# A change to a kernel

A Trainium2 kernel in raw Bass. Each change is traced through the code before it is run; then its result is given, and at the end why.

## The inputs

The reference program's inputs, by name, type and shape:

~~~text
L0_attn_x: float32 [4, 512, 256]
L0_attn_W_xproj: float32 [96, 256]
L0_attn_W_dt: float32 [256, 64]
L0_attn_b_dt: float32 [256]
L0_attn_A_log: float32 [256, 16]
L0_attn_D_param: float32 [256]
L0_ffn_gate_w: float32 [16, 256]
L0_ffn_expert_gate_up: float32 [16, 352, 256]
L0_ffn_expert_down: float32 [16, 256, 176]
L0_ffn_shared_gate_up: float32 [1408, 256]
L0_ffn_shared_down: float32 [256, 704]
L0_ffn_shared_gate_vec: float32 [1, 256]
L1_attn_in_proj_w: float32 [1344, 256]
L1_attn_conv_w: float32 [768, 4]
L1_attn_conv_b: float32 [768]
L1_attn_dt_bias: float32 [64]
L1_attn_A_log: float32 [64]
L1_attn_D: float32 [64]
L1_attn_norm_w: float32 [512]
L1_attn_out_proj_w: float32 [256, 512]
L1_ffn_gate_w: float32 [16, 256]
L1_ffn_w1: bfloat16 [16, 176, 256]
L1_ffn_w2: bfloat16 [16, 256, 176]
L1_ffn_w3: bfloat16 [16, 176, 256]
L1_ffn_sw1: bfloat16 [352, 256]
L1_ffn_sw2: bfloat16 [256, 352]
L1_ffn_sw3: bfloat16 [352, 256]
~~~

## The kernel

This version passes the check below. Parts that the changes do not touch are left out, as marked.

~~~python
from contextlib import ExitStack
import numpy as np
import concourse.bass as bass
from concourse import mybir
F32 = mybir.dt.float32
BF16 = mybir.dt.bfloat16
F16 = mybir.dt.float16
I32 = mybir.dt.int32
U32 = mybir.dt.uint32
ALU = mybir.AluOpType
ACT = mybir.ActivationFunctionType
X = mybir.AxisListType.X
P = 128
NB, L, D = 4, 512, 256
T = NB * L
TT = T // P
KD = D // P
E = 16
FI = 176
# ... lines 20 to 28 left out
NT0, NT1 = tiles_of(K0), tiles_of(K1)
MAXT = NT0 + AHEAD
# ... lines 31 to 34 left out
class Tally:
    def __init__(self, sem):
        self.sem, self.n, self.base = sem, 0, 0
    def done(self, ins):
        ins.then_inc(self.sem, 1)
        self.n += 1
        return self.now
    @property
    def now(self):
        return self.base + self.n
    def enter(self, i, per):
        self.start, self.per = self.n, per
        self.base, self.n = self.start + i * per, 0
    def leave(self, count):
        assert self.n == self.per, (self.n, self.per)
        self.base, self.n = 0, self.start + count * self.per
def build(nc, a, out):
    with ExitStack() as ctx:
        _program(nc, a, out, ctx)
def _program(nc, a, out, ctx):
    def sem(name):
# ... lines 56 to 61 stand in the diff
    before = sb("before", [P, P])
    iota = sb("iota", [P, P])
    iota128 = sb("iota128", [P, E])
    token_id = sb("token_id", [P, TT])
    not_first = sb("not_first", [P, E, TT])
    x0 = sb("x0", [P, TT, D])
    xnT = sb("xnT", [P, KD, T])
    stats = sb("stats", [P, TT, 6])
    ln = sb("ln", [P, 6, TT])
    token_i = sb("token_i", [P, MAXT], I32)
    to_i = sb("to_i", [P, MAXT], I32)
    slot_w = sb("slot_w", [P, 5])
    past_end = sb("past_end", [P, 1])
    expert_i = sb("expert_i", [P, MAXT], I32)
    xg = sb("xg", [P, 5, D + E])
    xgT = sb("xgT", [P, 2, KD, P])
    act_t = sb("act_t", [P, 2, FI])
# ... lines 79 to 84 stand in the diff
    gu1_f = nc.dram_tensor("gu1_f", (E, D, 2 * FI), F32).ap()
    down1_f = nc.dram_tensor("down1_f", (E, FI, D), F32).ap()
    w_cast, cleared = sem("w_cast"), sem("cleared")
    consts_ready = sem("consts_ready")
    x_loaded = sem("x_loaded")
    out_stored = sem("out_stored")
    vec, sca, poo = Tally(sem("vec")), Tally(sem("sca")), Tally(sem("poo"))
    waits_apart = sem("waits_apart")
    def apart(eng):
        eng.sem_inc(waits_apart, 1)
    once = {n: sem(n) for n in ("rms_in", "rms_out", "score_in", "score_out", "mask_ready", "onehots", "tokens")}
    class Layer:
        def __init__(self, l):
            self.rms_in, self.rms_out, self.xn_rows = once["rms_in"], once["rms_out"], sem(f"xn_rows{l}")
# ... lines 99 to 111 left out
            self.hT_ready, self.y_full, self.y_ready = sem(f"hT_ready{l}"), sem(f"y_full{l}"), sem(f"y_ready{l}")
# ... lines 113 to 118 left out
    ly = [Layer(0), Layer(1)]
    def shared_done(l):
        return NB * 4 + SH_BANKS[l]
    def layernorm_vector(v, l, xn):
        s = ly[l]
# ... lines 124 to 146 left out
        for t in range(TT):
            nc.vector.tensor_scalar(xn[:, t, :], x0[:, t, :], mean[:, t:t + 1], r[:, t:t + 1],
                                    ALU.subtract, ALU.mult).then_inc(s.xn_rows, 1)
    def layernorm_scalar(act, l):
        s = ly[l]
# ... lines 152 to 159 left out
    def layernorm_tensor(pe, l, xn):
        s = ly[l]
        if l == 0:
            pe.wait_ge(consts_ready, 1)
        for g in range(KD * TT // 4):
            k, q = g % KD, g // KD
            pe.wait_ge(s.xn_rows, 4 * q + 4)
# ... lines 167 to 171 left out
    def layernorm_sync(sp, l, xn):
        s = ly[l]
        sp.wait_ge(s.xn_rows, TT)
        sp.dma_start(xn_d[l].rearrange("(t p) d -> p t d", p=P)[:, :, 0:D], xn[:, :, :]).then_inc(s.xn_stored, 16)
    def clear_sums(sp):
        sp.wait_ge(consts_ready, 1)
        for to in (sum1_d, sum0_d[1]):
            sp.dma_start(to.rearrange("(t p) d -> p t d", p=P), yo[:, 0:1, :].to_broadcast([P, TT + 1, D])).then_inc(cleared, 16)
        sp.dma_start(sum0_d[0][T:, :], yo[:, 0, :]).then_inc(cleared, 16)
    def combine_store(sp, l, m):
        sp.wait_ge(ly[l].combined, 1)
        sp.wait_ge(ly[l].xn_stored, 16)
        sp.dma_start(xn_d[l].rearrange("(t p) d -> p t d", p=P)[:, :, D:], m["combine"]).then_inc(ly[l].xn_stored, 16)
    def route_tensor(pe, l, K, wr, nr, m):
        s = ly[l]
        NT = (NT0, NT1)[l] + AHEAD
# ... lines 188 to 206 left out
    def route_logits_tensor(pe, l, wr):
        s = ly[l]
# ... lines 209 to 216 left out
    def route_by_token_tensor(pe, l, m):
        s = ly[l]
# ... lines 219 to 222 left out
    def route_ranks_tensor(pe, l, m):
        s = ly[l]
# ... lines 225 to 228 left out
    def route_tokens_tensor(pe, l, K, m):
        s = ly[l]
        NT = (NT0, NT1)[l] + AHEAD
# ... lines 232 to 236 left out
    def route_scalar(act, l, m):
        s = ly[l]
        act.wait_ge(s.score_in, l + 1)
        nc.scalar.activation(m["score"], m["score"], ACT.Exp, scale=(1.0, -1.0)[l]).then_inc(s.score_out, 1)
    def route_rows_of_logits_vector(v, l, m):
        s = ly[l]
        v.wait_ge(s.logits, 1)
        nc.vector.tensor_copy(m["wide"], bank[:, 6, :]).then_inc(s.logits, 1)
    def route_scores_vector(v, l, nr, m):
        s = ly[l]
# ... lines 247 to 251 left out
        if l == 0:
            vec.done(nc.vector.tensor_reduce(m["mx"], logits[:, :, 0:E], X, ALU.max))
            v.wait_ge(vec.sem, vec.now)
            nc.vector.tensor_tensor(score, logits[:, :, 0:E], m["mx"].unsqueeze(2).to_broadcast([P, TT, E]),
# ... lines 256 to 258 left out
    def route_top_vector(v, l, m):
        s = ly[l]
# ... lines 261 to 278 left out
    def route_mask_vector(v, l, K, m):
        s = ly[l]
        score, chosen = m["score"], m["chosen"]
        v.wait_ge(vec.sem, vec.now)
        vec.done(nc.vector.tensor_tensor(score, score, m["mx"].unsqueeze(2).to_broadcast([P, TT, E]), ALU.mult))
        flat = chosen.rearrange("p t k e -> p (t k) e")
        vec.done(nc.vector.tensor_tensor(flat, m["idx"].rearrange("p t k -> p (t k)").unsqueeze(2).to_broadcast([P, TT * K, E]),
                                         iota[:, None, 0:E].to_broadcast([P, TT * K, E]), ALU.is_equal))
# ... lines 287 to 291 left out
    def route_count_vector(v, l, m):
        s = ly[l]
# ... lines 294 to 300 left out
        vec.done(nc.vector.tensor_tensor(m["cmp"], incl[:, :, TT - 1:TT].to_broadcast([P, E, E]),
                                         iota128[:, None, :].to_broadcast([P, E, E]), ALU.is_gt))
# ... lines 303 to 309 left out
    def route_tiles_vector(v, l, m):
        NT = (NT0, NT1)[l] + AHEAD
        pos = m["pos"]
        v.wait_ge(vec.sem, vec.now)
        vec.done(nc.vector.tensor_tensor(m["q_cmp"], m["tile_end"].unsqueeze(1).to_broadcast([P, NT, E]),
                                         iota[:, 0:NT, None].to_broadcast([P, NT, E]), ALU.is_le))
        vec.done(nc.vector.scalar_tensor_tensor(pos, m["ntile"].unsqueeze(2).to_broadcast([P, E, TT]), float(P), pos,
# ... lines 317 to 319 left out
    def route_slots_vector(v, l, K, m):
        NT = (NT0, NT1)[l] + AHEAD
# ... lines 322 to 339 left out
    def route_rows_vector(v, l, K, m, n0, n1):
        v.wait_ge(vec.sem, vec.now)
        n = n1 - n0
        vec.done(nc.vector.tensor_tensor(m["row_1h"][:, n0:n1, :], m["row_f"][:, n0:n1].unsqueeze(2).to_broadcast([P, n, P]),
                                         iota[:, None, :].to_broadcast([P, n, P]), ALU.is_equal))
    def route_tile_rows_vector(v, l, K, m, n0, n1):
        NT = (NT0, NT1)[l] + AHEAD
        v.wait_ge(vec.sem, vec.now)
        n = n1 - n0
        vec.done(nc.vector.tensor_tensor(m["tile_1h"][:, n0:n1, :], m["tile_f"][:, n0:n1].unsqueeze(2).to_broadcast([P, n, NT]),
                                         iota[:, None, 0:NT].to_broadcast([P, n, NT]), ALU.is_equal))
    def route_token_rows_vector(v, l, K, m, t0, t1):
        s = ly[l]
        NT = (NT0, NT1)[l] + AHEAD
        v.wait_ge(vec.sem, vec.now)
        by_token = m["tile_1h"].rearrange("p (t k) q -> p t (k q)", k=K)[:, t0:t1, :]
        last = nc.vector.tensor_tensor(by_token, by_token, token_id[:, t0:t1, None].to_broadcast([P, t1 - t0, K * NT]), ALU.mult)
        if t1 == TT:
            vec.done(last)
            v.wait_ge(vec.sem, vec.now)
            v.sem_inc(s.onehots, 1)
        else:
            vec.done(last)
    def route_index_vector(v, l, m):
        s = ly[l]
        NT = (NT0, NT1)[l] + AHEAD
# ... lines 366 to 370 left out
    def route_vector(v, l, K, nr, m):
        s = ly[l]
        NT = (NT0, NT1)[l] + AHEAD
# ... lines 374 to 377 left out
        if l == 0:
            vec.done(nc.vector.tensor_reduce(m["mx"], logits[:, :, 0:E], X, ALU.max))
            v.wait_ge(vec.sem, vec.now)
            nc.vector.tensor_tensor(score, logits[:, :, 0:E], m["mx"].unsqueeze(2).to_broadcast([P, TT, E]),
# ... lines 382 to 400 left out
        vec.done(nc.vector.tensor_tensor(score, score, m["mx"].unsqueeze(2).to_broadcast([P, TT, E]), ALU.mult))
        chosen = m["chosen"]
        flat = chosen.rearrange("p t k e -> p (t k) e")
        vec.done(nc.vector.tensor_tensor(flat, idx.rearrange("p t k -> p (t k)").unsqueeze(2).to_broadcast([P, TT * K, E]),
                                         iota[:, None, 0:E].to_broadcast([P, TT * K, E]), ALU.is_equal))
# ... lines 406 to 417 left out
        vec.done(nc.vector.tensor_tensor(m["cmp"], incl[:, :, TT - 1:TT].to_broadcast([P, E, E]),
                                         iota128[:, None, :].to_broadcast([P, E, E]), ALU.is_gt))
# ... lines 420 to 426 left out
        vec.done(nc.vector.tensor_tensor(m["q_cmp"], m["tile_end"].unsqueeze(1).to_broadcast([P, NT, E]),
                                         iota[:, 0:NT, None].to_broadcast([P, NT, E]), ALU.is_le))
        v.wait_ge(vec.sem, vec.now)
        vec.done(nc.vector.tensor_reduce(m["q_sum"], m["q_cmp"], X, ALU.add))
        vec.done(nc.vector.scalar_tensor_tensor(pos, m["ntile"].unsqueeze(2).to_broadcast([P, E, TT]), float(P), pos,
# ... lines 432 to 452 left out
        vec.done(nc.vector.tensor_tensor(m["row_1h"], m["row_f"].unsqueeze(2).to_broadcast([P, n, P]),
                                         iota[:, None, :].to_broadcast([P, n, P]), ALU.is_equal))
        vec.done(nc.vector.tensor_tensor(m["tile_1h"], m["tile_f"].unsqueeze(2).to_broadcast([P, n, NT]),
                                         iota[:, None, 0:NT].to_broadcast([P, n, NT]), ALU.is_equal))
        v.wait_ge(vec.sem, vec.now)
        by_token = m["tile_1h"].rearrange("p (t k) q -> p t (k q)", k=K)
        nc.vector.tensor_tensor(by_token, by_token,
                                token_id[:, :, None].to_broadcast([P, TT, K * NT]), ALU.mult).then_inc(s.onehots, 1)
# ... lines 461 to 465 left out
    def route_memory(scr, l, K, nr):
        NT = (NT0, NT1)[l] + AHEAD
# ... lines 468 to 498 left out
    def shared_tensor(pe, l, F, sg, su, sd, shT):
        s = ly[l]
# ... lines 501 to 520 left out
    def shared_scalar(act, l, F, th, beside=None):
        s = ly[l]
# ... lines 523 to 534 left out
    def shared_vector(v, l, F, th, shT, scale, beside=None):
        s = ly[l]
# ... lines 537 to 561 left out
    def shared_up_tensor(pe, l, F, sg, su, n):
        s = ly[l]
# ... lines 564 to 571 left out
    def shared_down_tensor(pe, l, F, sd, shT, c, j):
        s = ly[l]
# ... lines 574 to 581 left out
    def shared_tanh(act, l, th, n):
        s = ly[l]
# ... lines 584 to 586 left out
    def shared_silu(v, l, th, shT, n):
        s = ly[l]
# ... lines 589 to 594 left out
    def shared_add(v, l, scale, c, j):
        s = ly[l]
# ... lines 597 to 604 left out
    UN = N0 * 4
    with ExitStack() as c0:
# ... lines 607 to 637 left out
        after = M0 + m0["words"]
        assert TT * D <= M0 and after + TT * E <= (KD * 2 * FI + 2 * D) * E
# ... lines 640 to 642 left out
        s = ly[0]
# ... lines 644 to 650 left out
        hc_ready, y_added = sem("hc_ready"), [sem(f"y_added{bp}") for bp in range(2)]
# ... lines 652 to 672 left out
        def side_scalar(act, n):
# ... lines 674 to 676 left out
            elif n >= 2 * NB:
                c, hf = divmod(n - 2 * NB, 2)
                at = slice(c * 512, (c + 1) * 512)
# ... lines 680 to 683 left out
        def side_vector(v, n):
            if NB <= n < 2 * NB:
                at = slice((n - NB) * 512, (n - NB + 1) * 512)
# ... lines 687 to 698 left out
            elif n >= 2 * NB:
                c, hf = divmod(n - 2 * NB, 2)
                at = slice(c * 512, (c + 1) * 512)
# ... lines 702 to 738 left out
        def phase0_scalar(act):
# ... lines 740 to 755 left out
            for bp in range(2):
                for hf in range(2):
                    at = slice(bp * LB, (bp + 1) * LB)
                    nc.scalar.activation(dx[:, hf, at], dx[:, hf, at], ACT.Ln, bias=1.0).then_inc(z_log, 1)
        def phase0_vector(v):
# ... lines 761 to 804 left out
            for j in range(4):
                bp, hf = divmod(j, 2)
                at = slice(bp * LB, (bp + 1) * LB)
# ... lines 808 to 814 left out
        TICKS0 = UN * UNIT
        assert TICKS0 >= TILE * (NT0 + 2)
# ... lines 817 to 819 left out
        def unit_views(u):
            n, bp, hf = u // 4, u // 2 % 2, u % 2
            return n, hf, slice(bp * LB, (bp + 1) * LB)
# ... lines 823 to 826 left out
        def rows_product(pe, row, first, pair, full):
            bp = pair % 2
            for f in range(2):
                at = slice(bp * LB + f * 512, bp * LB + f * 512 + 512)
                last = nc.tensor.matmul(bank[:, first + f, :], pick[:, row:row + 1].to_broadcast([96, P]), parts[:, at],
# ... lines 832 to 837 left out
        def c_product(pe, pair):
            if pair:
                pe.wait_ge(hc_ready, 2 * pair)
# ... lines 841 to 854 left out
        def hid_transposes(pe, q):
            pe.wait_ge(s.hid_ready, q + 1)
            if q:
                pe.wait_ge(s.y_ready, q)
# ... lines 859 to 867 left out
        def layer0_tensor(pe):
# ... lines 869 to 872 left out
            for t in range(TICKS0):
                q, part = divmod(t, TILE)
                pair = (t + 1) // (2 * UNIT)
                if t % (2 * UNIT) == 2 * UNIT - 1 and pair < UN // 2:
                    b_product(pe, pair)
                if part == 1 and q < NT0:
                    hid_transposes(pe, q)
                if part == 1 and q + 2 < NT0:
# ... lines 881 to 883 left out
                if part == 0 and q + 1 < NT0:
                    gate_up(pe, q + 1)
                if part == 2 and q < NT0:
# ... lines 887 to 899 left out
        def gate_tanh(act, q):
            act.wait_ge(s.gu_full, q + 1)
            nc.scalar.activation(act_t[:, q % 2, :], bank[:, GB + q % 2, 0:FI], ACT.Tanh, scale=0.5).then_inc(s.tanh_ready, 1)
# ... lines 903 to 905 left out
        def y_copy(act, q):
            act.wait_ge(s.y_full, q + 1)
            if q > 4:
                act.wait_ge(s.added[(q - 5) % 2], 16 * ((q - 5) // 2 + 1))
            nc.scalar.activation(yo[:, q % 5, :], bank[:, HY, 0:D], ACT.Copy, scale=slot_w[:, q % 5:q % 5 + 1]).then_inc(s.y_ready, 1)
        def layer0_scalar(act):
            act.wait_ge(neg_a, 2)
            act.wait_ge(cleared, 48)
            act.wait_ge(delta_ready, 1)
            decay(act, 0)
            act.wait_ge(s.sh_out, NB * 4)
            for hf in range(2):
                nc.scalar.activation(y[:, :, hf, :], xnT[:, hf, :].rearrange("p (b t) -> p b t", t=LB), ACT.Copy, scale=d_par[:, hf:hf + 1]).then_inc(y_init, 1)
# ... lines 919 to 924 stand in the diff
                q, part = divmod(t, TILE)
                if part == 0 and q + 1 < NT0:
                    gate_tanh(act, q + 1)
                if part == 1 and q < NT0:
                    hT_copy(act, q)
                if part == 1 and q + 2 < NT0:
                    xT_copy(act, q + 2)
                if part == 2 and q < NT0:
                    y_copy(act, q)
                if t % UNIT == 0 and t // UNIT + 1 < UN:
                    decay(act, t // UNIT + 1)
        def silu(v, q):
            v.wait_ge(s.tanh_ready, q + 1)
            first = vec.done(nc.vector.scalar_tensor_tensor(act_t[:, q % 2, :], act_t[:, q % 2, :], 1.0, bank[:, GB + q % 2, 0:FI], ALU.add, ALU.mult))
            v.wait_ge(vec.sem, first)
            nc.vector.scalar_tensor_tensor(hid[:, q % 2, :], act_t[:, q % 2, :], 0.5, bank[:, GB + q % 2, FI:2 * FI],
# ... lines 941 to 943 left out
        def layer0_vector(v):
            for t in range(TICKS0):
# ... lines 946 to 948 left out
                if part == 2 and q + 1 < NT0:
# ... lines 950 to 966 left out
                if t % UNIT == 2:
                    v.wait_ge(c_full, pair + 1)
                    v.wait_ge(da_free, u + 1)
                    nc.vector.tensor_tensor(h, h, both(CROW), ALU.mult).then_inc(hc_ready, 1)
        def add_scan(pool, pair):
            pool.wait_ge(hc_ready, 2 * pair + 2)
# ... lines 973 to 976 left out
        def scatter_add(pool, q):
            pool.wait_ge(s.y_ready, q + 1)
# ... lines 979 to 987 left out
        def layer0_pool(pool):
# ... lines 989 to 995 left out
            for t in range(TICKS0 + 1):
# ... lines 997 to 999 left out
                if part == 0 and q + 6 < NT0:
                    gather(pool, q + 6)
                if part == 2 and 1 <= q <= NT0:
# ... lines 1003 to 1006 left out
        def sums0_load(sp):
            for k in range(2):
                sp.wait_ge(s.added[k], 16 * (NT0 // 2))
            for b in range(NB):
                rows = slice(4 * b, 4 * b + 4)
                for to, src in zip((odd_sum, x0), sum0_d[::-1]):
                    sp.dma_start(to[:, rows, :], src[b * L:(b + 1) * L, :].rearrange("(t p) d -> p t d", p=P)).then_inc(x_back[b], 16)
        def scan_out_tensor(pe):
            pe.wait_ge(s.y_ready, NT0)
            for t in range(TT):
                if t % 8 == 0:
                    pe.wait_ge(y_added[t // 8], 16 * (UN // 4))
# ... lines 1019 to 1022 left out
                nc.tensor.matmul(bank[:, XB + t % 4, 0:D], ident[:, :], odd_sum[:, t, :], start=True, stop=False)
                for hf in range(2):
                    last = nc.tensor.matmul(bank[:, XB + t % 4, hf * P:(hf + 1) * P], y[:, t // 8, hf, t % 8 * P:(t % 8 + 1) * P], ident[:, :],
                                            start=False, stop=(hf == 1))
                last.then_inc(yT_full, 1)
        def scan_out_vector(v):
            for t in range(TT):
                v.wait_ge(yT_full, t + 1)
                if t % 4 == 0:
                    v.wait_ge(x_back[t // 4], 32)
                nc.vector.tensor_tensor(x0[:, t, :], bank[:, XB + t % 4, 0:D], x0[:, t, :], ALU.add).then_inc(yT_free, 1)
                if t:
                    v.wait_ge(yT_free, t)
# ... lines 1036 to 1042 stand in the diff
    HP = HEADS // 2
    CH = L // Q
    PAIRS = CH // 2
    WF, WR = KD * 2 * FI + 2 * D, 3
    with ExitStack() as c1a, ExitStack() as c1:
        q1 = ly[1]
        w_in = sb("w_in", [P, KD, DI + C1], F32, c1)
        w_dt1 = sb("w_dt1", [P, KD, 2, HP], F32, c1)
        w_out = sb("w_out", [P, G1, D], F32, c1)
        norm_w = sb("norm_w", [P, G1], F32, c1)
        d_head = sb("d_head", [P, G1], F32, c1)
        conv_w = sb("conv_w", [P, C1 // P, 4], F32, c1)
        conv_b = sb("conv_b", [P, C1 // P], F32, c1)
        dt_b = sb("dt_b", [P, 2], F32, c1)
        a1 = sb("a1", [P, 2], F32, c1)
        SEG = Q + 24 + 6
        seg_l = sb("seg_l", [SEG, 2, G1, P], BF16, c1)
        xpad = sb("xpad", [P, 2, 3 + L], F32, c1)
        crow = sb("crow", [SEG, 2, HP, Q], BF16, c1)
        xq = sb("xq", [P, 2, HP // 2, 3, 2, HD], F32, c1)
        xd = sb("xd", [P, 2, HP, HD], F32, c1)
        w_dt_raw = xd[:, :, :, :].rearrange("p a n d -> p (a n d)")[:, 0:KD * 6 * HP].rearrange("p (k n) -> p k n", k=KD)
# ... lines 1065 to 1074 left out
        hg = areaD[:, 2048:4096].rearrange("p (g t) -> p g t", g=G1)
# ... lines 1076 to 1079 left out
        assert TT * D + m1["words"] + TT * E <= 11776
# ... lines 1081 to 1088 left out
        restart = sb("restart", [P, L], F32, c1a)
# ... lines 1090 to 1092 left out
        xb = sb("xb", [P, 2, G1, L], F32, c1)
        xB = sb("xB", [P, 2, CH, 2, Q], F32, c1)
        xC = sb("xC", [P, 2, L], F32, c1)
        gz_odd = sb("gz_odd", [P, G1, L], F32, c1)
        gz = (areaD[:, 4096:6144].rearrange("p (g t) -> p g t", g=G1), gz_odd)
        sq = sb("sq", [P, G1, P], F32, c1)
        sq_sum = sb("sq_sum", [P, P], F32, c1)
        ob = sb("ob", [P, PAIRS, D + 2], F32, c1)
        dw = sb("dw", [P, 2, CH, NB, HP], F32, c1)
        ecn = sb("ecn", [P, PAIRS, NB, HP, 2], F32, c1)
        dec = sb("dec", [P, 2, CH, HEADS], F32, c1)
        S = sb("S", [P, 2, DI], F32, c1)
        gb = sb("gb", [P, 2, Q + P], F32, c1)
        ys = sb("ys", [P, DI], F32, c1)
        rows1 = [z.rearrange("p (t d) -> p t d", d=D) for z in (xb[:, 0, 0:2, :].rearrange("p g t -> p (g t)"), xb[:, 0, 2:4, :].rearrange("p g t -> p (g t)"),
                                                                areaD[:, 4096:5120], areaD[:, 5120:6144])]
        rs = sb("rs", [P, 4, PAIRS], F32, c1)
        def hk(z):
            return z.rearrange("p h (k t) -> p h k t", t=Q)
        cp_d = nc.dram_tensor("cp_d", (3, CH, NB * HP, 2 * Q), BF16).ap()
        dec_d = nc.dram_tensor("dec_d", (NB, CH, HP, 2), F32).ap()
# ... lines 1114 to 1119 stand in the diff
        heads_stored, dw_taken = sem("heads_stored"), sem("dw_taken")
        conv_sum, conv_tanh, conv_out, gate_done = (sem(n) for n in ("conv_sum", "conv_tanh", "conv_out", "gate_done"))
        xt_full, xt_used, st_full, s_ready, yo_full, m_ready, m_used = (
            sem(n) for n in ("xt_full", "xt_used", "st_full", "s_ready", "yo_full", "m_ready", "m_used"))
        y_tok, yt_full, y_read, hg_ready, sq_ready, ssq_in, ssq_out, x_done = (
            sem(n) for n in ("y_tok", "yt_full", "y_read", "hg_ready", "sq_ready", "ssq_in", "ssq_out", "x_done"))
        sq_summed = sem("sq_summed")
        crow_in = [sem(f"crow_in{k}") for k in range(2)]
        dec_in = [sem(f"dec_in{k}") for k in range(2)]
        ring_full = [sem(f"ring_full{k}") for k in range(2)]
        ring_free = [sem(f"ring_free{k}") for k in range(2)]
        w_in_slot = [sem(f"w_in_slot{k}") for k in range(WR)]
        rows_in = [sem(f"rows_in{b}") for b in range(NB)]
        ST, XT, CS, YB, EB = 2, 5, 3, 4, 6
        SH = HP * HD
        st_sum = bank[:, ST:CS + 1, 0:SH].rearrange("p h (n d) -> p h n d", d=HD)
        CONV_ORDER = (4, 5, 0, 1, 2, 3)
        NPROJ = len(CONV_ORDER) + G1
# ... lines 1138 to 1140 left out
        for n in range(CHUNKS + 1):
# ... lines 1142 to 1144 left out
            for g in range(G1):
                if n < CHUNKS:
                    PIECES.append((b, "seg", step, g))
                if b + 1 < NB and (step * G1 + g) % 3 == 1 and (step * G1 + g) // 3 < NPROJ:
                    PIECES.append((b + 1, "proj", (step * G1 + g) // 3))
# ... lines 1150 to 1167 left out
        def group(b, step, g):
            return (b * CH + step) * G1 + g
        def proj_at(n, g, late):
            b, step = divmod(n, CH)
            m, left = divmod(step * G1 + g - 1 - late, 3)
# ... lines 1173 to 1175 left out
        def parts_at(n, g):
            return parts_of(NPROJ + n * G1 + g)
# ... lines 1178 to 1181 left out
        def expert_tensor(pe, n):
            q, part = divmod(n, 3)
            if part == 0 and q < NT1:
                eb = EB + q % 2
                pe.wait_ge(q1.gathered[q % 4], 16 * (q // 4 + 1))
                if q >= 2:
                    pe.wait_ge(q1.y_ready, q - 1)
# ... lines 1189 to 1210 left out
        def expert_scalar(act, n):
# ... lines 1212 to 1222 left out
            if part == 2 and q < NT1:
                act.wait_ge(q1.gu_full, q + 1)
                nc.scalar.activation(act_t[:, q % 2, :], bank[:, EB + q % 2, 0:FI], ACT.Tanh, scale=0.5).then_inc(q1.tanh_ready, 1)
            if part == 2 and 1 <= q <= NT1:
# ... lines 1227 to 1229 left out
                nc.scalar.activation(yo[:, (q - 1) % 4, :], bank[:, EB + (q - 1) % 2, 0:D], ACT.Copy,
                                     scale=slot_w[:, (q - 1) % 4:(q - 1) % 4 + 1]).then_inc(q1.y_ready, 1)
        def expert_vector(v, n):
            q, part = divmod(n, 3)
            if part == 0 and 1 <= q <= NT1:
                par, eb = (q - 1) % 2, EB + (q - 1) % 2
                v.wait_ge(q1.tanh_ready, q)
                vec.done(nc.vector.scalar_tensor_tensor(act_t[:, par, :], act_t[:, par, :], 1.0, bank[:, eb, 0:FI], ALU.add, ALU.mult))
                v.wait_ge(vec.sem, vec.now)
                nc.vector.scalar_tensor_tensor(hid[:, par, :], act_t[:, par, :], 0.5, bank[:, eb, FI:2 * FI], ALU.mult, ALU.mult).then_inc(q1.hid_ready, 1)
# ... lines 1240 to 1250 left out
            pool.wait_ge(q1.xn_stored, 32)
            for q in range(NT1 + 3):
                if q < NT1:
                    if q >= 4:
                        pool.wait_ge(q1.xT_ready, q - 3)
                    nc.gpsimd.indirect_dma_start(xg[:, q % 4, :], None, xn_d[1],
                                                 bass.IndirectOffsetOnAxis(ap=token_i[:, q:q + 1], axis=0)).then_inc(q1.gathered[q % 4], 16)
                if q >= 3:
                    scatter_add1(pool, q - 3)
        def scatter_add1(pool, q):
            pool.wait_ge(q1.y_ready, q + 1)
            if q:
# ... lines 1263 to 1293 stand in the diff
                for u in range(2):
                    last = nc.gpsimd.tensor_copy(w_dt1[:, k, u, :].rearrange("p (g h j) -> p g h j", h=2, j=4), by_head[:, k, u, 0:4, :, :])
# ... lines 1296 to 1308 stand in the diff
                sp.dma_start(a1[b * HP:(b + 1) * HP, :], heads_d[1]).then_inc(w_heads, 16)
            for to, src in ((w_in[:, :, :], a["w_in1"].rearrange("(k p) n -> p k n", p=P)),
                            (w_out[:, :, :], a["w_out1"].rearrange("(g p) d -> p g d", p=P)),
                            (norm_w[:, :], a["norm_w"]), (d_head[:, :], a["d_head"]),
                            (conv_w[:, :, :].rearrange("p j i -> p (j i)"), a["conv_w"]), (conv_b[:, :], a["conv_b"])):
                sp.dma_start(to, src).then_inc(w_ssd, 16)
        UPS1 = NB * F1
        RANKS1_UP, TOKENS1_UP = 4, 10
        def downs1_at(n):
            return (n - F1 - 1) // F1 if n > F1 and (n - 1) % F1 == 0 else None
        def dt_tensor(pe, hf):
            pe.wait_ge(w_dt_ready, 2 * KD)
            if hf:
                pe.wait_ge(dt_act, hf)
            for k in range(KD):
                for b in range(NB):
                    last = nc.tensor.matmul(bank[b * HP:(b + 1) * HP, 7, :], w_dt1[:, k, hf, :], xnT[:, k, b * L:(b + 1) * L],
# ... lines 1326 to 1357 left out
        def dt_sum_vector(v):
            v.wait_ge(a_ready, 2)
            v.wait_ge(consts1, 1)
# ... lines 1361 to 1364 left out
            for hf in range(2):
                vec.done(nc.vector.tensor_tensor_scan(cT[:, hf, :], restart[:, :], rest1[:, hf, :], 0.0, ALU.mult, ALU.add))
            v.wait_ge(vec.sem, vec.now)
            for hf in range(2):
                by_chunk = hk(cT)[:, hf]
                last = nc.vector.tensor_tensor(l1[:, hf, :, :], by_chunk[:, :, Q - 1:Q].to_broadcast([P, CH, Q]), by_chunk, ALU.subtract)
# ... lines 1371 to 1483 left out
        def heads_out_sync(sp):
# ... lines 1485 to 1488 left out
            for b in range(NB):
                for hf in range(2):
                    sp.dma_start(dec_d[b].rearrange("k n h -> n k h")[:, :, hf], e1[b * HP:(b + 1) * HP, hf, Q - 1::Q],
# ... lines 1492 to 1494 left out
        def scan1_sync(sp):
            def heads_of(b):
                if b > 1:
                    state_of(sp, b - 1, 0)
                sp.dma_start(dec[:, b % 2, :, :].rearrange("p k h -> p (k h)"),
                             dec_d[b:b + 1].rearrange("b k n h -> b (k n h)").to_broadcast([P, CH * HEADS])).then_inc(dec_in[b % 2], 16)
            def crow_of(n):
                b, kk = divmod(n, CH)
                if n > 1:
                    sp.wait_ge(m_ready, group(b, kk, 0) - G1 + 1)
                for r in range(3):
                    of_b = cp_d[r, kk, b * HP:(b + 1) * HP, :]
                    sp.dma_start(seg_l[Q + 8 * r:Q + 8 * r + 8, kk % 2, :, :], of_b.rearrange("(g j) x -> j g x", j=8)).then_inc(crow_in[kk % 2], 16)
# ... lines 1508 to 1514 stand in the diff
            for t in range(NPROJ):
                for m in parts_of(t):
                    expert_sync(sp, m)
            crow_of(1)
            for n in range(CHUNKS + 1):
                b, step = divmod(n, CH)
                for g in range(G1):
                    if g == 0 and 0 < n < CHUNKS - 1:
                        crow_of(n + 1)
                    for m in parts_at(n, g):
                        expert_sync(sp, m)
                if step == 2 and b + 1 < NB:
# ... lines 1527 to 1536 left out
        def scan1_tensor(pe):
            pe.wait_ge(consts1, 2)
# ... lines 1539 to 1541 left out
            def output(b, t):
                o, full = make(pe, b, "out", t)
                pe.wait_ge(sq_summed, b * PAIRS + t + 1)
                for g in range(G1):
                    nc.tensor.matmul(o[:, 0:D], hg[:, g, t * P:(t + 1) * P], w_out[:, g, :], start=(g == 0), stop=(g == G1 - 1))
                nc.tensor.matmul(o[:, D:D + 2], sq_sum[:, :], ones[:, 0:2], start=True, stop=True).then_inc(full, 1)
            def segment(b, step, g):
# ... lines 1549 to 1552 left out
                nc.tensor.matmul(o[:, :], seg_l[:, step % 2, g, :], crow[:, step % 2, 8 * g:8 * g + 8, :].rearrange("p j t -> p (j t)"),
# ... lines 1554 to 1564 left out
            for n in range(CHUNKS + 1):
# ... lines 1566 to 1568 left out
                at = slice(step * Q, (step + 1) * Q)
                if n < CHUNKS:
# ... lines 1571 to 1578 left out
                    for g in range(G1):
                        for hf in range(2):
                            last = nc.tensor.matmul(bank[hf * Q:hf * Q + Q, XT, g * Q:(g + 1) * Q], xb[:, par, g, at],
                                                    ident[:, :].rearrange("p (n h d) -> p n h d", h=2, d=HD)[:, :, hf, :], start=True, stop=True)
                    last.then_inc(xt_full, 1)
                for g in range(G1):
# ... lines 1585 to 1598 left out
                    if g == 0 and n < CHUNKS and step:
# ... lines 1600 to 1605 left out
                        for hf, to in enumerate((ST, CS)):
                            r = slice(hf * Q, (hf + 1) * Q)
# ... lines 1608 to 1615 left out
                if n % 2 == 0 and n:
                    pair = (n - 2) // 2
                    pe.wait_ge(y_tok, pair + 1)
                    half = slice(0, P) if pair % PAIRS else slice(Q, P)
                    for g in range(G1):
                        last = nc.tensor.matmul(bank[:, YB, g * P + half.start:(g + 1) * P], ys[half, g * P:(g + 1) * P], ident[half, half],
                                                start=False, stop=(g == G1 - 1))
# ... lines 1623 to 1633 left out
        def scan1_scalar(act):
            act.wait_ge(consts1, 2)
# ... lines 1636 to 1654 left out
            def projected(b, m):
# ... lines 1656 to 1662 left out
                else:
# ... lines 1664 to 1666 left out
                    else:
                        act.wait_ge(gate_done, b * G1 + g - 1)
# ... lines 1669 to 1680 left out
            for n in range(CHUNKS + 1):
# ... lines 1682 to 1689 left out
                for g in range(G1):
# ... lines 1691 to 1710 left out
        def weights1_vector(v):
# ... lines 1712 to 1714 left out
            for g in range(G1):
                vec.done(nc.vector.tensor_scalar(w_out[:, g, :], w_out[:, g, :], norm_w[:, g:g + 1], None, ALU.mult))
            v.wait_ge(vec.sem, vec.now)
            v.sem_inc(dt_dve, 1)
        def scan1_vector(v):
            v.wait_ge(consts1, 2)
# ... lines 1721 to 1725 left out
            def silu_of(b, n):
                v.wait_ge(conv_tanh, b * 6 + n + 1)
                j = CONV_ORDER[n]
                if j == G1:
# ... lines 1730 to 1732 left out
                else:
                    to = xb[:, b % 2, j, :] if j < G1 else xC[:, b % 2, :]
                    last = nc.vector.scalar_tensor_tensor(to, tb[:, n % 2, :], 1.0, cv[:, n % 2, :], ALU.add, ALU.mult)
                last.then_inc(conv_out, 1)
            def products(b, step, g):
                taken(v, b, "seg", step, g)
                if b * CH + step:
                    v.wait_ge(m_used, group(b, step, g) - G1 + 1)
                nc.vector.tensor_tensor(mm[:, g, :].rearrange("p (j t) -> p j t", t=Q), ex[:, g % 2, :].rearrange("p (j t) -> p j t", t=Q),
                                        gb[:, step % 2, 0:Q].unsqueeze(1).to_broadcast([P, 8, Q]), ALU.mult).then_inc(m_ready, 1)
            def gated(b, t):
                at = slice(t * P, (t + 1) * P)
                v.wait_ge(yt_full, b * PAIRS + t + 1)
                for g in range(G1):
# ... lines 1747 to 1749 left out
            def gate(b, t):
                at = slice(t * P, (t + 1) * P)
# ... lines 1752 to 1799 left out
            for n in range(CHUNKS + 1):
                b, step = divmod(n, CH)
                ob_, old = divmod(n - 1, CH)
                if n % 2 == 0 and n:
                    t = (n - 2) // 2 % PAIRS
                    half = slice(0, P) if t else slice(Q, P)
                    v.wait_ge(yo_full, ob_ * PAIRS + t + 1)
                    nc.vector.tensor_tensor(ys[half, :].rearrange("p (h d) -> p h d", d=HD), bank[half, CS, :].rearrange("p (h d) -> p h d", d=HD),
                                            ecn[half, t, ob_, :, :].rearrange("p n h -> p (n h)").unsqueeze(2).to_broadcast([half.stop - half.start, HEADS, HD]),
# ... lines 1809 to 1814 left out
                if n < CHUNKS:
                    v.wait_ge(xt_full, n + 1)
                    for z in range(2):
                        for hf in range(2):
                            r = slice(hf * Q, (hf + 1) * Q)
                            x_half = bank[r, XT, 0:HP * HD].rearrange("p (a u d) -> p a u d", u=2, d=HD)
                            to = (xq[r, step % 2, :, 0:3:2, hf, :], xd[r, step % 2, :, :].rearrange("p (a u) d -> p a u d", u=2))[z]
                            last = nc.vector.tensor_tensor(to, x_half, dw[r, z, step, b, :].rearrange("p (a u) -> p a u", u=2).unsqueeze(3)
                                                           .to_broadcast([Q, HP // 2, 2, HD]), ALU.mult)
                    last.then_inc(xt_used, 1)
                    taken(v, b, "gb", step)
                for g in range(G1):
# ... lines 1827 to 1844 left out
                    if g == 1 and n < CHUNKS and step > 1:
# ... lines 1846 to 1849 left out
                        s_new, s_old = (S[:, k % 2, :].rearrange("p (h d) -> p h d", d=HD) for k in (step, old))
                        decayed = vec.done(nc.vector.tensor_tensor(s_new, s_old, dec[:, b % 2, old, :].unsqueeze(2).to_broadcast([P, HEADS, HD]), ALU.mult))
                    if g == 2 and n < CHUNKS and step:
                        v.wait_ge(st_full, b * (CH - 1) + old + 1)
                        s_sum = S[:, step % 2, :].rearrange("p (n h d) -> p h n d", h=2, d=HD)
# ... lines 1855 to 1872 left out
        def constants(pool):
            def credit(semaphore, n):
                pool.sem_inc(semaphore, n)
            for q in ly:
                credit(q.sh_free, 2)
            for l in range(2):
                credit(ly[l].sh_pfree, SH_BANKS[l])
            poo.done(nc.gpsimd.memset(ident[:, :], 0.0))
            poo.done(nc.gpsimd.memset(ones[:, :], 1.0))
            poo.done(nc.gpsimd.memset(not_first[:, :, :], 1.0))
            poo.done(nc.gpsimd.memset(yo[:, 0, :], 0.0))
            poo.done(nc.gpsimd.memset(pick[:, :], 0.0))
            pool.wait_ge(poo.sem, poo.now)
            poo.done(nc.gpsimd.affine_select(out=ident[:, :], in_=ident[:, :], compare_op=ALU.not_equal, fill=1.0,
                                             base=0, pattern=[[-1, P]], channel_multiplier=1))
            poo.done(nc.gpsimd.affine_select(out=before[:, :], in_=ones[:, :], compare_op=ALU.is_gt, fill=0.0,
                                             base=0, pattern=[[1, P]], channel_multiplier=-1))
            poo.done(nc.gpsimd.memset(not_first[:, :, 0:1], 0.0))
            for part in range(3):
                poo.done(nc.gpsimd.affine_select(out=pick[:, 0:2 * N0], in_=pick[:, 0:2 * N0], compare_op=ALU.not_equal, fill=1.0,
                                                 base=-part * 2 * N0, pattern=[[-1, 2 * N0]], channel_multiplier=1))
                pool.wait_ge(poo.sem, poo.now)
            poo.done(nc.gpsimd.iota(iota[:, :], [[1, P]], base=0, channel_multiplier=0, allow_small_or_imprecise_dtypes=True))
            poo.done(nc.gpsimd.iota(iota128[:, :], [[P, E]], base=0, channel_multiplier=0, allow_small_or_imprecise_dtypes=True))
            poo.done(nc.gpsimd.iota(past_end[:, :], [[0, 1]], base=T + 1, channel_multiplier=1, allow_small_or_imprecise_dtypes=True))
            poo.done(nc.gpsimd.iota(token_id[:, :], [[P, TT]], base=1, channel_multiplier=1, allow_small_or_imprecise_dtypes=True))
            pool.wait_ge(poo.sem, poo.now)
            pool.sem_inc(consts_ready, 1)
# ... lines 1901 to 1909 left out
        def load0_sync(sp):
            sp.dma_start(x0[:, :, :], a["x"].rearrange("(t p) d -> p t d", p=P)).then_inc(x_loaded, 16)
            wx = a["w_xproj"].rearrange("(k p) e -> p k e", p=P)
            for r in range(3):
                sp.dma_start(wbc[:, :, r, :], wx[:, :, R0:]).then_inc(w_scan, 16)
            sp.dma_start(wdr[:, :, :], wx[:, :, 0:R0]).then_inc(w_scan, 16)
            sp.dma_start(wdt[:, :], a["w_dt"]).then_inc(w_scan, 16)
            sp.dma_start(b_dt[:, :], a["b_dt"]).then_inc(w_scan, 16)
            sp.dma_start(a_neg[:, :, 0:N0], a["a_log0"].rearrange("(h p) n -> p h n", p=P)).then_inc(w_scan, 16)
            sp.dma_start(d_par[:, :], a["d_par"]).then_inc(s.w_router, 16)
            sp.dma_start(wr0[:, :, 0:E + 1], a["gate0"].rearrange("(k p) e -> p k e", p=P)).then_inc(s.w_router, 16)
            sp.dma_start(sg0[:, :, 0:SI0], a["sgate0"].rearrange("(k p) f -> p k f", p=P)).then_inc(s.w_shared, 16)
            sp.dma_start(su0[:, :, 0:SI0], a["sup0"].rearrange("(k p) f -> p k f", p=P)).then_inc(s.w_shared, 16)
            full = SI0 // P
            sp.dma_start(sd0[:, 0:full, :], a["sdown0"][0:full * P, :].rearrange("(f p) d -> p f d", p=P)).then_inc(s.w_shared, 16)
# ... lines 1925 to 1930 stand in the diff
            combine_store(sp, 0, m0)
            sp.wait_ge(s.indices, 1)
            sp.wait_ge(s.xn_stored, 32)
            sp.wait_ge(s.score2_in, 1)
            load_gate_up(sp, 1)
            load_down(sp)
        def pads0_vector(v):
            vec.done(nc.vector.memset(wr0[:, :, E + 1:], 0.0))
            vec.done(nc.vector.memset(sg0[:, :, SI0:], 0.0))
            vec.done(nc.vector.memset(su0[:, :, SI0:], 0.0))
            rest = SI0 % P
# ... lines 1942 to 1957 stand in the diff
            vec.done(nc.vector.memset(sg1[:, :, SI1:], 0.0))
            vec.done(nc.vector.memset(su1[:, :, SI1:], 0.0))
            rest = SI1 % P
            nc.vector.memset(sd1[rest:P, F1 - 1, :], 0.0).then_inc(q1.pads, 1)
        block = ctx.enter_context(nc.Block())
        @block.sync
        def _(sp):
            load0_sync(sp)
# ... lines 1966 to 1971 stand in the diff
            sp.wait_ge(w_cast, 32)
            heads_out_sync(sp)
            scan1_sync(sp)
# ... lines 1975 to 1980 stand in the diff
            experts1_pool(pool)
        @block.scalar
        def _(act):
            layernorm_scalar(act, 0)
            phase0_scalar(act)
            layer0_scalar(act)
            layernorm_scalar(act, 1)
            phase1_scalar(act)
            dw_scalar(act)
            scan1_scalar(act)
        @block.tensor
        def _(pe):
# ... lines 1993 to 2013 left out
def kernel(**inputs):
# ... lines 2015 to 2022 left out
    DI, HEADS = 512, 64
# ... lines 2024 to 2027 left out
    arrays = dict(
# ... lines 2029 to 2037 left out
        w_in1=last_first(proj[:-HEADS]),
        w_dt1=last_first(np.repeat(by_half(proj[-HEADS:])[:, None], 3, axis=1).reshape(6 * 32, D)),
        w_out1=last_first(g["L1_attn_out_proj_w"]), norm_w=columns(g["L1_attn_norm_w"]),
        d_head=columns(np.repeat(g["L1_attn_D"], DI // HEADS)),
# ... lines 2042 to 2047 left out
    aps = {n: nc.dram_tensor(f"in_{n}", v.shape, mybir.dt.from_np(v.dtype), kind="ExternalInput").ap() for n, v in arrays.items()}
    out = nc.dram_tensor("out", (T, D), F32, kind="ExternalOutput").ap()
# ... lines 2050 to 2052 left out
~~~

## The check

Each version is built for the chip and then run in the instruction-level simulator with its race detector on. The run must end, and the outputs must be finite and agree with the reference within bounds. A version can fail by a data race, a semaphore race, a deadlock, NaN or inf, wrong values, a read of memory that it has not written, or a refusal by the build. The simulator fills memory that was never written with NaN and refuses most reads of bytes that still belong to an earlier tile.

## Change 1, to the kernel above

~~~diff
--- before.py
+++ after.py
@@ -56,6 +56,7 @@
         return ctx.enter_context(nc.semaphore(name))
     def sb(name, shape, dt=F32, at=ctx):
         return at.enter_context(nc.sbuf_tensor(name, shape, dt))
+    Q = 64
     bank = ctx.enter_context(nc.psum_tensor("bank", [P, 8, 512], F32))
     ident = sb("ident", [P, P])
     ones = sb("ones", [P, P])
@@ -79,6 +80,9 @@
     hid = sb("hid", [P, 2, FI])
     hidT = sb("hidT", [FH, 2, 2, P])
     yo = sb("yo", [P, 5, D])
+    pat = act_t[0:Q + 30, :, :].rearrange("p a f -> p (a f)").bitcast(BF16)[:, 0:P + 8 * Q]
+    seg_pat, crow_pat = pat[:, 0:P], pat[0:Q + 24, P:]
+    pat_d = nc.dram_tensor("pat_d", (Q + 30, P + 8 * Q), BF16).ap()
     xn_d = [nc.dram_tensor(f"xn_d{l}", (T, D + E), F32).ap() for l in range(2)]
     sum0_d = [nc.dram_tensor(f"sum0_{k}", (T + P, D), F32).ap() for k in range(2)]
     sum1_d = nc.dram_tensor("sum1", (T + P, D), F32).ap()
@@ -919,6 +923,7 @@
                 if hf == 0:
                     xT_copy(act, 0)
             act.wait_ge(delta_ready, 4)
+            act.wait_ge(pattern_stored, 16)
             gate_tanh(act, 0)
             xT_copy(act, 1)
             for t in range(TICKS0):
@@ -1036,7 +1041,8 @@
                     vec.done(nc.vector.bn_stats(stats[:, t - 1, :], x0[:, t - 1, :]))
             v.wait_ge(yT_free, TT)
             vec.done(nc.vector.bn_stats(stats[:, TT - 1, :], x0[:, TT - 1, :]))
-    HEADS, HD, NS, C1, Q = 64, 8, 128, 768, 64
+    HEADS, HD, NS, C1 = 64, 8, 128, 768
+    assert Q == 64
     DI = HEADS * HD
     NEVER = -1e38
     G1 = DI // P
@@ -1114,6 +1120,7 @@
         heads_d = [nc.dram_tensor(n, (HP, 2), F32).ap() for n in ("dt_b_d", "a_log_d")]
         heads_in, w_dt_ready, w_ssd, a_ready, consts1 = (sem(n) for n in ("heads_in", "w_dt_ready", "w_ssd", "a_ready", "consts1"))
         w_heads = sem("w_heads")
+        patterns, pattern_stored, pattern_rows = sem("patterns"), sem("pattern_stored"), sem("pattern_rows")
         dt_pe, dt_act, dt_dve = sem("dt_pe"), sem("dt_act"), sem("dt_dve")
         DT_TAKEN, DT_LOG, DT_E, DT_EXP = 2, 3, 4, 5
         DT_SUM, CP_READY, DT_W, W_READY = 1, 2, 3, 4
@@ -1263,31 +1270,46 @@
                 pool.wait_ge(q1.added[0], 16 * q)
             nc.gpsimd.indirect_dma_start(sum1_d, bass.IndirectOffsetOnAxis(ap=to_i[:, q:q + 1], axis=0),
                                          yo[:, q % 4, :], None, compute_op=ALU.add).then_inc(q1.added[0], 16)
+        def patterns_pool(pool):
+            by_head = seg_pat[:, :].rearrange("p (h t) -> p h t", t=Q)
+            by_group = crow_pat[:, :].rearrange("p (j t) -> p j t", t=Q)
+            rows = slice(Q, Q + 24)
+            poo.done(nc.gpsimd.memset(seg_pat[:, :], 0.0))
+            poo.done(nc.gpsimd.memset(crow_pat[:, :], 0.0))
+            pool.wait_ge(poo.sem, poo.now)
+            poo.done(nc.gpsimd.affine_select(out=by_group[0:Q], in_=by_group[0:Q], compare_op=ALU.is_ge, fill=NEVER,
+                                             base=0, pattern=[[0, 8], [1, Q]], channel_multiplier=-1))
+            poo.done(nc.gpsimd.affine_select(out=by_head[0:Q], in_=by_head[0:Q], compare_op=ALU.not_equal, fill=1.0,
+                                             base=0, pattern=[[0, 2], [-1, Q]], channel_multiplier=1))
+            for part in range(3):
+                poo.done(nc.gpsimd.affine_select(out=by_group[rows], in_=by_group[rows], compare_op=ALU.not_equal, fill=-1.0,
+                                                 base=-part * 8, pattern=[[-1, 8], [0, Q]], channel_multiplier=1))
+                poo.done(nc.gpsimd.affine_select(out=by_head[Q:], in_=by_head[Q:], compare_op=ALU.not_equal, fill=1.0,
+                                                 base=-(24 + 2 * part), pattern=[[-1, 2], [0, Q]], channel_multiplier=1))
+                pool.wait_ge(poo.sem, poo.now)
+            pool.sem_inc(patterns, 1)
+        def patterns_store(sp):
+            sp.wait_ge(patterns, 1)
+            sp.dma_start(pat_d, pat).then_inc(pattern_stored, 16)
+        def crow_pattern_sync(sp):
+            sp.wait_ge(pattern_stored, 16)
+            sp.wait_ge(ly[0].y_ready, NT0)
+            sp.dma_start(crow[0:Q + 24, :, :, :].rearrange("p s (g j) t -> p (s g) (j t)", j=8),
+                         pat_d[0:Q + 24, P:].unsqueeze(1).to_broadcast([Q + 24, 2 * G1, 8 * Q])).then_inc(pattern_rows, 16)
+        def seg_pattern_sync(sp):
+            sp.wait_ge(q1.xn_rows, TT)
+            sp.dma_start(seg_l[:, :, :, :].rearrange("p s g x -> p (s g) x"),
+                         pat_d[:, 0:P].unsqueeze(1).to_broadcast([SEG, 2 * G1, P])).then_inc(pattern_rows, 16)
         def scan1_constants(pool):
-            sel = seg_l[:, :, :, :].rearrange("p s g (h t) -> p (s g) h t", t=Q)
-            rows = slice(Q, SEG)
-            poo.done(nc.gpsimd.memset(seg_l[:, :, :, :], 0.0))
-            poo.done(nc.gpsimd.memset(crow[0:Q + 24, :, :, :], 0.0))
+            pool.wait_ge(ly[0].y_ready, NT0)
             poo.done(nc.gpsimd.memset(xpad[:, :, 0:3], 0.0))
             poo.done(nc.gpsimd.memset(xq[:, :, :, :, :, :], 0.0))
-            pool.wait_ge(poo.sem, poo.now)
-            poo.done(nc.gpsimd.affine_select(out=crow[0:Q, :, :, :], in_=crow[0:Q, :, :, :], compare_op=ALU.is_ge, fill=NEVER,
-                                             base=0, pattern=[[0, 2 * HP], [1, Q]], channel_multiplier=-1))
-            poo.done(nc.gpsimd.affine_select(out=sel[0:Q], in_=sel[0:Q], compare_op=ALU.not_equal, fill=1.0,
-                                             base=0, pattern=[[0, 4 * G1], [-1, Q]], channel_multiplier=1))
-            by_group = crow[Q:Q + 24, :, :, :].rearrange("p s (g j) t -> p (s g) j t", j=8)
-            for part in range(3):
-                poo.done(nc.gpsimd.affine_select(out=by_group, in_=by_group, compare_op=ALU.not_equal, fill=-1.0,
-                                                 base=-part * 8, pattern=[[0, 2 * G1], [-1, 8], [0, Q]], channel_multiplier=1))
-                poo.done(nc.gpsimd.affine_select(out=sel[rows], in_=sel[rows], compare_op=ALU.not_equal, fill=1.0,
-                                                 base=-(24 + 2 * part), pattern=[[0, 2 * G1], [-1, 2], [0, Q]], channel_multiplier=1))
-                pool.wait_ge(poo.sem, poo.now)
-            pool.sem_inc(consts1, 1)
-            pool.sem_inc(consts1, 1)
-        def dt_weights_pool(pool):
             poo.done(nc.gpsimd.memset(restart[:, :], 1.0))
             pool.wait_ge(poo.sem, poo.now)
-            nc.gpsimd.memset(restart[:, :].rearrange("p (k t) -> p k t", t=Q)[:, :, 0:1], 0.0).then_inc(consts1, 1)
+            poo.done(nc.gpsimd.memset(restart[:, :].rearrange("p (k t) -> p k t", t=Q)[:, :, 0:1], 0.0))
+            pool.wait_ge(poo.sem, poo.now)
+            pool.sem_inc(consts1, 2)
+        def dt_weights_pool(pool):
             pool.wait_ge(heads_in, 16 * 5)
             by_head = w_dt_raw.rearrange("p k (h q j u) -> p k u q h j", h=2, j=4, u=2)
             for k in range(KD):
@@ -1296,13 +1318,14 @@
                     last.then_inc(w_dt_ready, 1)
         W_SSD = 16 * 6
         def head_weights(sp):
-            sp.wait_ge(q1.xn_rows, 1)
+            sp.wait_ge(ly[0].y_ready, NT0)
             sp.dma_start(w_dt_raw, a["w_dt1"].rearrange("(k p) n -> p k n", p=P)).then_inc(heads_in, 16)
             for to, src in zip(heads_d, (a["dt_b1"], a["a_log1"])):
                 for h in range(2):
                     sp.dma_start(to.rearrange("(q h j) u -> q h j u", h=2, j=4)[:, h, :, :],
                                  src[0:HP, :].rearrange("(q j u) h -> q j u h", j=4, u=2)[:, :, :, h], allow_slow_non_contiguous=True).then_inc(heads_in, 16)
         def scan1_weights(sp):
+            seg_pattern_sync(sp)
             sp.wait_ge(heads_in, 16 * 5)
             for b in range(NB):
                 sp.dma_start(dt_b[b * HP:(b + 1) * HP, :], heads_d[0]).then_inc(w_heads, 16)
@@ -1508,7 +1531,7 @@
                     sp.dma_start(crow[Q + 24 + 2 * r:Q + 26 + 2 * r, kk % 2, :, :],
                                  of_b.rearrange("n (h t) -> h n t", h=2)).then_inc(crow_in[kk % 2], 16)
             heads_of(0)
-            sp.wait_ge(consts1, 2)
+            sp.wait_ge(pattern_rows, 16 * 2)
             crow_of(0)
             for m in range(-5, 0):
                 expert_sync(sp, m)
@@ -1925,6 +1948,7 @@
             sp.dma_start(sd0[0:SI0 - full * P, full, :], a["sdown0"][full * P:, :]).then_inc(s.w_shared, 16)
             layernorm_sync(sp, 0, xn_tok)
             clear_sums(sp)
+            patterns_store(sp)
             sp.wait_ge(s.xn_stored, 16)
             sp.wait_ge(s.tr_full, KD * TT // 4)
             load_gate_up(sp, 0)
@@ -1942,16 +1966,16 @@
             last = nc.vector.memset(sd0[rest:P, F0 - 1, :], 0.0)
             last.then_inc(s.pads, 1)
         def load1_pool(pool):
-            pool.wait_ge(q1.xn_rows, 1)
+            pool.wait_ge(hc_ready, UN)
             pool.dma_start(wr1[:, :, 0:E], a["gate1"].rearrange("(k p) e -> p k e", p=P)).then_inc(q1.w_router, 16)
             pool.dma_start(sg1[:, :, 0:SI1], a["sgate1"].rearrange("(k p) f -> p k f", p=P)).then_inc(q1.w_shared, 16)
             pool.dma_start(su1[:, :, 0:SI1], a["sup1"].rearrange("(k p) f -> p k f", p=P)).then_inc(q1.w_shared, 16)
             full = SI1 // P
             pool.dma_start(sd1[:, 0:full, :], a["sdown1"][0:full * P, :].rearrange("(f p) d -> p f d", p=P)).then_inc(q1.w_shared, 16)
             pool.dma_start(sd1[0:SI1 - full * P, full, :], a["sdown1"][full * P:, :]).then_inc(q1.w_shared, 16)
+            scan1_constants(pool)
             dt_weights_pool(pool)
             pool.wait_ge(w_dt_ready, 2 * KD)
-            scan1_constants(pool)
             pool.wait_ge(q1.indices, 1)
         def pads1_vector(v):
             vec.done(nc.vector.memset(wr1[:, :, E:], 0.0))
@@ -1966,6 +1990,7 @@
             sums0_store(sp)
             sums0_load(sp)
             head_weights(sp)
+            crow_pattern_sync(sp)
             layernorm_sync(sp, 1, xn_tok1)
             scan1_weights(sp)
             combine_store(sp, 1, m1)
@@ -1975,6 +2000,7 @@
         @block.gpsimd
         def _(pool):
             constants(pool)
+            patterns_pool(pool)
             cast_weights(pool)
             layer0_pool(pool)
             load1_pool(pool)
~~~

### Trace

1. Hunks in order.
- `Q = 64` moves to the head of `_program`, with an assert later.
- `pat` is a BF16 view of `act_t`, rows 0:94. `pat_d` is a new DRAM tensor.
- `layer0_scalar` gains `pattern_stored >= 16` before `gate_tanh(act, 0)`.
- Three semaphores are new: `patterns`, `pattern_stored`, `pattern_rows`.
- `patterns_pool` builds one copy of the pattern; `patterns_store`, `crow_pattern_sync` and `seg_pattern_sync` move it through DRAM.
- `scan1_constants` keeps `xpad`, `xq` and `restart`, behind `ly[0].y_ready >= NT0`. `consts1` now totals 2.
- `head_weights` waits `ly[0].y_ready` instead of `q1.xn_rows`.
- `scan1_sync` waits `pattern_rows >= 32` instead of `consts1`.
- `load1_pool` waits `hc_ready >= UN` instead of `q1.xn_rows >= 1`, and runs the constants before `dt_weights_pool`.

2. Names and the size of `pat`. The phase functions run inside the engine blocks at the end, after the semaphores are bound, so the closures resolve. `act_t` has 2 * 176 fp32 = 1408 bytes a partition, which is 704 BF16 columns. The view takes 128 + 512 = 640. Its rows are 64 + 30 = 94, equal to `SEG = Q + 24 + 6`. `crow_pat` has 88 rows. The view fits.

3. Does the pattern equal the old contents? `by_group[0:Q]` is [64, 8, 64] with value t - p, kept where >= 0, else `NEVER`: the old causal mask for each head. `by_head[0:Q]` puts 1 at p = t for both halves. For rows 64:88, part 0 sets -1 at p = j, part 1 at 8 + j, part 2 at 16 + j, as before. For `by_head[Q:]`, the hits are relative rows 24 + h, 26 + h and 28 + h, ending at 29, the last of 30 rows. The values agree.

4. Ordering inside `patterns_pool`. The Trainium skill's GPSIMD Engine Reference says successive Pool instructions are no barrier between Q7 cores. Here the two memsets are followed by `pool.wait_ge(poo.sem, poo.now)`. The first two selects touch rows 0:64, the part loop rows 64 and up, and each part ends in a wait before the next rewrites the same rows. `patterns` rises after the last wait. All operands are SBUF.

5. `act_t` borrowed early. Pool writes it, SP reads it after `sp.wait_ge(patterns, 1)`, and ACT first overwrites it in `gate_tanh(act, 0)` after `pattern_stored` 16. A single DMA increments that semaphore. Vector's `silu(0)` waits `tanh_ready` 1, so it follows. No other printed early user of `act_t` appears. Could SP hang at `patterns`? `clear_sums` needs only `consts_ready`, and `patterns_pool` directly follows `constants` on Pool without waiting on SP. No cycle arises.

6. The copies back. `crow[0:88]` becomes [88, 8, 512]: s steps 2048 elements and g steps 512, so (s g) merges with 4 * 512 = 2048. The source is [88, 1, 512] broadcast to [88, 8, 512]. `seg_l` becomes [94, 8, 128] from [94, 1, 128]. Both sides are BF16, so HWDGE needs no cast, and a source may repeat. The DRAM read after write is held by `sp.wait_ge(pattern_stored, 16)`, which precedes both on SP.

7. Readers of the pattern. `crow_of(0)` overwrites `seg_l` rows 64:88 by DMA; `sp.wait_ge(pattern_rows, 16 * 2)` needs both full increments. PE reads these buffers; its `crow_in` wait is in left-out lines. Every `crow_in` increment comes from a DMA issued after that SP wait, so a wait on it would carry the pattern too.

8. `consts1`. Printed waits are 1 in `dt_sum_vector` and 2 in the three scan engines. The new `pool.sem_inc(consts1, 2)` meets both, after the waits for `restart`, `xpad` and `xq`. The two `restart` memsets overlap and are separated by a `poo` wait.

9. Now the bytes beneath the phase 1 buffers. The `c0` stack ends before `c1` opens, so `c1` tensors occupy bytes that phase 0 used. Formerly every early write in phase 1 followed `xn_rows >= 1`, which stands after `scan_out_tensor` has read all of `odd_sum` and `y`. Sizes from the start of `c1`: `w_in` 0 to 10240, `w_dt1` 2 * 2 * 32 * 4 = 512 to 10752, `w_out` 4096 to 14848, small parameters to about 15040, `seg_l` to about 17088, `xpad` to about 21208, `crow` to about 29400, `xq` to about 35544, `xd` to about 37592. The `c0` allocations are left out.

10. Which of these does each new wait protect? `y_ready >= NT0` says the layer 0 expert products are over. `hc_ready >= UN` says the last vector product with C is over. Neither says that `scan_out_tensor` has finished. That code starts with `pe.wait_ge(s.y_ready, NT0)` and afterwards reads `odd_sum[:, t, :]` and `y[:, t // 8, ...]` for t = 0 to 15. `odd_sum` is 16 * 256 * 4 = 16384 bytes; `y`, if fp32 with LB = 1024, is the same size.

11. The diff treats the buffers differently: `crow` (17 KiB and up) is filled after `y_ready`, while `seg_l` (15040 to 17088) is held for `q1.xn_rows >= TT`. That fits a 16384-byte live buffer at the foot of `c0`, covering `seg_l`'s start and ending before `xpad`. A 16 KiB buffer starting above 10752 and touching `seg_l` would also cover `xpad`, which is now written early.

12. What does `dt_weights_pool` write? `w_dt1`, bytes 10240 to 10752, by `nc.gpsimd.tensor_copy`. Its only printed wait is `pool.wait_ge(heads_in, 16 * 5)`. `heads_in` comes from `head_weights`, previously behind `sp.wait_ge(q1.xn_rows, 1)` and now behind `sp.wait_ge(ly[0].y_ready, NT0)`. Pool's own earlier waits are `hc_ready` and `y_ready`. So the copy to `w_dt1` has lost its order after `scan_out_tensor`'s reads. If the low 16 KiB hold `odd_sum` or `y`, these accesses are unordered.

13. Remaining places. `load1_pool`'s DMAs into `wr1`, `sg1`, `su1`, `sd1` start after `hc_ready >= UN`, while the last `add_scan` completion is counted by `y_added`, which is not waited there. Whether those weights lie over the scan's source is in left-out lines. The early `w_dt_raw` load lies in `xd`, far above `seg_l`. No wait cycle appears: `head_weights` and `crow_pattern_sync` need only values reached in layer 0, and `layernorm_sync` needs nothing later from SP.

14. Weighing. Pattern values, shapes, the loan of `act_t` and semaphore totals hold. The weak spot is early writing over phase 0 bytes: `w_dt1` lost its indirect `xn_rows` guard, although the lower-placed region seems to need the same guard that `seg_l` received. The layout is unseen, so this rests on sizes rather than a printed allocation. The forecast is a data race between Pool's `w_dt1` copies and the final scan reads, with a pass possible if `c0` puts other data there.

Verdict before the run: it fails with a data race (chance of passing: 46 in 100).

### Result

The version read memory that it had not written, or went out of bounds.

~~~text
RuntimeError: Attempt to read data for sbuf tensor act_t (id: 24) accessed memory that's partially uninitialized
~~~

## Trying a fix

The message names a read of `act_t` that meets bytes never written. `patterns_store` issues `sp.dma_start(pat_d, pat)`, and `pat` is the `act_t` view of `Q + 30` = 94 rows by `P + 8 * Q` = 640 BF16 columns. `patterns_pool` clears `seg_pat`, all 94 rows of columns 0:128, and `crow_pat`, only rows 0:88 of columns 128:640. Its selects stay inside those two views. Rows 88:94 of columns 128:640 are therefore unwritten when the DMA reads them, and no earlier printed line writes `act_t`. The change's memset of `crow_pat` beside a store of the full rectangle sets this off. A repair must make the cleared region cover the stored one. Clearing `pat` once does so and keeps one DMA and the count of 16 on `pattern_stored`.

~~~diff
--- before.py
+++ after.py
@@ -1275,6 +1275,5 @@
             by_group = crow_pat[:, :].rearrange("p (j t) -> p j t", t=Q)
             rows = slice(Q, Q + 24)
-            poo.done(nc.gpsimd.memset(seg_pat[:, :], 0.0))
-            poo.done(nc.gpsimd.memset(crow_pat[:, :], 0.0))
+            poo.done(nc.gpsimd.memset(pat[:, :], 0.0))
             pool.wait_ge(poo.sem, poo.now)
             poo.done(nc.gpsimd.affine_select(out=by_group[0:Q], in_=by_group[0:Q], compare_op=ALU.is_ge, fill=NEVER,
~~~

The memset now covers 94 rows by 640 columns, exactly what the store reads, and the existing `poo` wait puts it before every select. `poo` counts one event fewer, but the tally follows it, and `pattern_stored` still reaches 16. The copies back read the same values as before. The remaining risk is a race that this error hid: `w_dt1`, `crow` or the layer 1 weights written early over phase 0 bytes whose allocation is left out. A pass is the likelier outcome. Chance of passing: 76 in 100.

The patched version read memory that it had not written, or went out of bounds.

~~~text
RuntimeError: Attempt to read data for sbuf tensor y (id: 42) accessed memory that's potentially conflicting with
  - restart (line 58, 
~~~

### A second try, on top of the first

The first fault is gone: the store of `pat` no longer stops the run, and a second fault that it hid shows. The new message, cut after "line 58,", names a read of `y` whose bytes conflict with `restart`. `scan_out_tensor` reads `y` after `y_ready >= NT0`. `scan1_constants` writes `restart` after `hc_ready >= UN` and that same `y_ready`, so neither wait covers those reads. The change moved the memsets out of `dt_weights_pool`, behind `xn_rows >= 1`, and dropped that guard. The first layer 1 row follows `v.wait_ge(yT_free, TT)`, hence every read of `y` and `odd_sum`. The repair tried here restores this order before `restart`. Placed there, the wait also guards the later `w_dt1` copies, which step 12 suspects, and leaves `xpad`, `xq` and the weight loads early.

~~~diff
--- before.py
+++ after.py
@@ -1304,4 +1304,5 @@
             poo.done(nc.gpsimd.memset(xpad[:, :, 0:3], 0.0))
             poo.done(nc.gpsimd.memset(xq[:, :, :, :, :, :], 0.0))
+            pool.wait_ge(q1.xn_rows, 1)
             poo.done(nc.gpsimd.memset(restart[:, :], 1.0))
             pool.wait_ge(poo.sem, poo.now)
~~~

Pool now reaches `restart` and `w_dt1` only after all scan reads, as in the passing kernel. A deadlock is unlikely: Pool has already issued the layer 1 weight loads, and the old `load1_pool` waited for the same count before them. Totals are unchanged. The risk left is `xpad`, `xq`, `crow`, `w_dt_raw` or the weight loads over phase 0 bytes still in use, since the message is cut and the layout is left out; a pass is still likelier. Chance of passing: 77 in 100.

The patched version passed the check.

The run confirms the two patches together; the patched version was not run on a chip. The second wait cures the order before `restart`, giving up its early fill. No run tested the guard on `w_dt1` alone. The second try takes `scan_out_tensor` for the reader of `y`, but the message names no instruction; left-out lines may read `y` too. That layer 1's rows follow `yT_free` also rests on vector calls left out.

## Why change 1 failed

The rule that decides the first fault is the check's own: a DMA may not read unwritten SBUF memory. Before the change no DMA read a pattern from `act_t`; Pool built it directly in `seg_l` and `crow`, each cleared over the rows it used.

The hole's values never matter. `crow_pattern_sync` takes `pat_d[0:Q + 24, P:]` and `seg_pattern_sync` takes `pat_d[:, 0:P]`; neither touches that corner. On a chip stray bytes would travel to DRAM and stay unused, so only the checker objects to this fault.

The second fault falls under another rule of the check: a tensor that takes over freed bytes may be written only after the last access to the earlier one. A closed `c0` stack gives the addresses back and orders no engine. Before the change the wait at the head of `load1_pool` protected `restart`, since both `scan1_constants` and `dt_weights_pool` ran after it.

The trace in hindsight. Step 2 recorded 94 rows for `pat` and 88 for `crow_pat`, then closed with "The view fits". That tested capacity, not coverage. Step 4 checked the order of the two memsets and step 5 the order of SP's read; both took it that everything read had been written. Step 14 then counted the loan of `act_t` among the parts that hold, which is false for the same reason, and its forecast names another kind of failure than the first one reported.

Step 11 is also wrong in placing `crow` at "17 KiB and up": by step 9's sum `xpad` starts there and `crow` near 21 KiB.

Step 10 held the rule of the second fault: neither `y_ready` nor `hc_ready` shows that the scan output is finished. Step 12 applied it to `w_dt1`. The run reported `restart` instead, an early write that step 9's list omits and that step 8 checked only for its `poo` waits and the total of `consts1`. Step 1 says that `scan1_constants` keeps `restart`, which is false: the diff moves its memsets there from `dt_weights_pool`. In the patched version the wait on `q1.xn_rows` stands before both. Whether `w_dt1` conflicted too is not shown by any run.

To carry over. When a rectangle is initialised through sub-views and then moved by one DMA, subtract the written views from the region read, rows and columns both. A corner that no consumer uses still fails a check on unwritten reads. When a wait at the head of a function is weakened, list all writes behind it, and check each against the last readers of the bytes it reuses.
